# A change to a kernel

A Trainium2 kernel in Tile. Each change is traced through the code before it is run; then its result is given, and at the end why.

## The inputs

The reference program's inputs, by name, type and shape:

~~~text
x: float32 [12500, 128]
src: int32 [212500]
dst: int32 [212500]
edge_weight: float32 [212500]
L0_gnn_W1: float32 [128, 128]
L0_gnn_att_src1: float32 [4, 32]
L0_gnn_att_dst1: float32 [4, 32]
L0_gnn_bias1: float32 [128]
L0_gnn_W2: float32 [128, 128]
L0_gnn_att_src2: float32 [4, 32]
L0_gnn_att_dst2: float32 [4, 32]
L0_gnn_bias2: float32 [128]
L1_gnn_Wm: float32 [257, 128]
L1_gnn_bm: float32 [128]
L1_gnn_W1: float32 [256, 128]
L1_gnn_b1: float32 [128]
L1_gnn_W2: float32 [128, 128]
L1_gnn_b2: float32 [128]
~~~

## The kernel

This version passes the check below.

~~~python
from contextlib import ExitStack
import numpy as np
import concourse.bass as bass
import concourse.tile as tile
from concourse import mybir
from concourse._compat import with_exitstack
from concourse.bass import ds
F32 = mybir.dt.float32
I32 = mybir.dt.int32
BF = mybir.dt.bfloat16
AF = mybir.ActivationFunctionType
ALU = mybir.AluOpType
PSUM = bass.MemoryType.PSUM
DRAM = bass.MemoryType.DRAM
P = 128
N = 12500
E = 212500
H = 4
C = 32
T = 16
S = T * P
Q = 2024
NW = -(-E // Q)
NT = -(-N // P) + 1
NPAD = NT * P
FRONT = P
NCH = -(-E // S)
EPAD = -(-(FRONT + NCH * S + S + 2 * T) // P) * P
TAIL = 20000
BIG = 1.0e30
ROW = P + 2 * H
GROUPS = [1, 2, 4, 4, 4, 15, 15, 15, 15, 15, 15]
EARLY = 4
CHUNK = 6
ASIDE = {-1: [3, 2, 2, 2], 0: [2, 1, 1, 1, 1, 1, 1, 1, 1], 1: [1] * 16}
GAT = [0, 1, 0, 1, 0, 1, -1, -1, 0, 1, -1, 0, 1, 1, -1, 1]
GAT_TAIL = {-1: [0, 1, 0, 1, 0, 1, 0, 1, 0], 0: [1, 1, 2, 2, 2, 1, 1, 1, 1, 1]}
SAGE = [1, 0, 1, 0, 0, 1, 0, 0, -1, 0, -1, 0]
@with_exitstack
def body(ctx, tc, xT, xpad, src, dst, ew, W1, W1T, att, bias1, W2, W2T, bias2, Wm, bm, Wu, b1, Wo, b2, out):
    nc = tc.nc
    assert sum(GROUPS) == NW
    cst = ctx.enter_context(tc.tile_pool(name="cst", bufs=1))
    res = ctx.enter_context(tc.tile_pool(name="res", bufs=1))
    gp = ctx.enter_context(tc.tile_pool(name="gp", bufs=4))
    b2p = ctx.enter_context(tc.tile_pool(name="b2p", bufs=2))
    b6p = ctx.enter_context(tc.tile_pool(name="b6p", bufs=6))
    xp = ctx.enter_context(tc.tile_pool(name="xp", bufs=5))
    sp = ctx.enter_context(tc.tile_pool(name="sp", bufs=3))
    dp = ctx.enter_context(tc.tile_pool(name="dp", bufs=1, space=DRAM))
    ps = ctx.enter_context(tc.tile_pool(name="ps", bufs=2, space=PSUM))
    ps1 = ctx.enter_context(tc.tile_pool(name="ps1", bufs=1, space=PSUM))
    tab1 = dp.tile([NPAD, ROW], F32, name="tab1")
    tab2 = dp.tile([NPAD, ROW], F32, name="tab2")
    ytab = dp.tile([NPAD, P], F32, name="ytab")
    zctab = dp.tile([NPAD, 2 * P], F32, name="zctab")
    nc.scalar.preload_act_table_set("natural_log_exp_and_others")
    later = []
    def around(ap, off, n):
        return bass.AP(tensor=ap.tensor, offset=ap.offset + off, ap=[[T, P], [1, n]])
    def wtile(name, ap, shape, now=False):
        t = cst.tile(shape, F32, name=name)
        if now:
            nc.scalar.dma_start(t, ap)
        else:
            later.append((t, ap))
        return t
    def brow(name, ap):
        return wtile(name, bass.AP(tensor=ap.tensor, offset=ap.offset, ap=[[0, P], [1, P]]), [P, P])
    srcs = res.tile([P, NW, T], I32, name="srcs")
    nc.sync.dma_start(srcs[:, 0, :], around(src, FRONT, T))
    look = cst.tile([NW, 2, P + 1], I32, name="look")
    nc.sync.dma_start(look, bass.AP(tensor=dst.tensor, offset=dst.offset + FRONT - P,
                                    ap=[[Q, NW], [Q, 2], [1, P + 1]]))
    w1t = wtile("w1t", W1T, [P, P], True)
    attc = wtile("attc", att, [P, 4], True)
    w1e = cst.tile([P, ROW], F32, name="w1e")
    nc.scalar.dma_start(w1e[:, :P], W1)
    iota1 = cst.tile([P, P], F32, name="iota1")
    nc.gpsimd.iota(iota1, pattern=[[1, P]], base=1, channel_multiplier=0,
                   allow_small_or_imprecise_dtypes=True)
    pcol = cst.tile([P, 1], F32, name="pcol")
    nc.gpsimd.iota(pcol, pattern=[[0, 1]], base=1, channel_multiplier=1,
                   allow_small_or_imprecise_dtypes=True)
    qcol = cst.tile([P, 1], F32, name="qcol")
    nc.gpsimd.iota(qcol, pattern=[[0, 1]], base=0, channel_multiplier=Q,
                   allow_small_or_imprecise_dtypes=True)
    bmask = cst.tile([P, H], F32, name="bmask")
    nc.vector.memset(bmask, 0.0)
    for h in range(H):
        nc.vector.memset(bmask[h * C:(h + 1) * C, h:h + 1], 1.0)
    ident = cst.tile([P, P], F32, name="ident")
    nc.vector.tensor_scalar(ident, iota1, pcol, None, op0=ALU.is_equal)
    identb = cst.tile([P, P], BF, name="identb")
    nc.vector.tensor_copy(identb, ident)
    ones = cst.tile([P, P], F32, name="ones")
    nc.vector.memset(ones, 1.0)
    eps = cst.tile([P, 1], F32, name="eps")
    nc.vector.memset(eps, 1e-5)
    masks = cst.tile([P, 2], I32, name="masks")
    nc.vector.memset(masks[:, 0:1], -(1 << 8))
    nc.vector.memset(masks[:, 1:2], -(1 << 16))
    csm = []
    csl = []
    for i in range(2):
        t = cst.tile([H, P + 1], F32, name=f"csm{i}")
        nc.vector.memset(t[:, 0:1], -BIG)
        csm.append(t)
        t = cst.tile([P, P + 1], F32, name=f"csl{i}")
        nc.vector.memset(t[:, 0:1], -BIG)
        csl.append(t)
    def attention_columns(wt, we, k):
        amat = cst.tile([P, 2, H], F32, name=f"amat{k}")
        for i in range(2):
            nc.vector.tensor_scalar(amat[:, i, :], bmask, attc[:, k + i:k + i + 1], None, op0=ALU.mult)
        pa = ps1.tile([P, 512], F32, name="pa", tag="fin")
        nc.tensor.matmul(pa[:, :2 * H], wt, amat.rearrange("p a h -> p (a h)"), start=True, stop=True)
        nc.vector.tensor_copy(we[:, P:], pa[:, :2 * H])
    attention_columns(w1t, w1e, 0)
    nz = cst.tile([NW, 1], F32, name="nz")
    nc.vector.tensor_scalar(nz, pcol[:NW], 1.0, None, op0=ALU.is_gt)
    nwf = cst.tile([NW, 2], F32, name="nwf")
    nc.vector.tensor_tensor(nwf[:, 0:1], look[:, 0, P:], nz, op=ALU.mult)
    same = cst.tile([NW, 2, P], F32, name="same")
    nc.vector.tensor_tensor(same, look[:, :, :P], look[:, :, P:].to_broadcast([NW, 2, P]), op=ALU.is_equal)
    delta = cst.tile([NW, 2], F32, name="delta")
    nc.vector.tensor_reduce(delta, same, axis=mybir.AxisListType.X, op=ALU.add)
    wreg = cst.tile([NW, 2], I32, name="wreg")
    nc.vector.tensor_copy(wreg[:, 0:1], nwf[:, 0:1])
    nc.vector.tensor_tensor(wreg[:, 1:2], qcol[:NW], delta[:, 0:1], op=ALU.subtract)
    nwm1 = cst.tile([NW, 1], F32, name="nwm1")
    nc.vector.tensor_scalar(nwm1, nwf[:, 0:1], -1.0, None, op0=ALU.add)
    pnb = ps1.tile([P, 512], F32, name="pnb", tag="acc")
    nc.tensor.matmul(pnb[:, :NW], nwm1.to_broadcast([NW, P]), ident[:NW, :NW], start=True, stop=True)
    nbc = cst.tile([P, NW], F32, name="nbc")
    nc.vector.tensor_copy(nbc, pnb[:, :NW])
    flags = cst.tile([P, 3 + len(GROUPS)], F32, name="flags")
    nc.vector.memset(flags, 0.0)
    nc.vector.tensor_scalar(nwf[:, 1:2], look[:, 1, P:], float(N), None, op0=ALU.min)
    nc.vector.tensor_tensor(flags[:NW, 0:1], nwf[:, 1:2], nwf[:, 0:1], op=ALU.subtract)
    nc.vector.tensor_scalar(flags[:NW, 0:1], flags[:NW, 0:1], float(P), None, op0=ALU.is_gt)
    nc.vector.tensor_tensor(flags[:NW, 1:2], delta[:, 0:1], delta[:, 1:2], op=ALU.subtract)
    nc.vector.tensor_scalar(flags[:NW, 1:2], flags[:NW, 1:2], float(S - Q), None, op0=ALU.is_gt)
    nc.vector.tensor_scalar(flags[:NW, 2:3], delta[:, 0:1], float(P - 1), None, op0=ALU.is_gt)
    def reg(w, i, lo, hi, after):
        if w == 0:
            return 0
        with ExitStack() as st:
            if after is not None:
                st.enter_context(tc.issue_after(after.ins))
            return nc.sync.value_load(wreg[w:w + 1, i:i + 1], min_val=lo, max_val=hi)
    stored = []
    fetched = []
    def node_reg(w):
        return reg(w, 0, 0, N - 1, stored[-2] if len(stored) > 1 else None)
    def base_reg(w):
        return reg(w, 1, w * Q - P, w * Q, fetched[-3] if len(fetched) > 2 else None)
    class Window:
        pass
    every = {n: res.tile([P, NW, T], F32, name=n) for n in ("dl1", "dle", "neg", "isend", "leadn")}
    every["dlc"] = res.tile([P, NW], F32, name="dlc")
    every["u"] = res.tile([P, NW], F32, name="u")
    def edges(o, d, k, last=None):
        cur, prv, nxt = d[:, :, 1:T + 1], d[:, :, 0:T], d[:, :, 2:T + 2]
        shp = [P, k, T]
        nc.vector.tensor_tensor(o["isend"], cur, nxt, op=ALU.not_equal)
        if last is not None:
            nc.vector.tensor_tensor(o["isend"][:, 0, T - 1:], o["isend"][:, 0, T - 1:], last, op=ALU.max)
        nc.vector.tensor_tensor(o["neg"], cur, prv, op=ALU.is_equal)
        nc.vector.tensor_scalar(o["neg"], o["neg"], -1.0, BIG, op0=ALU.add, op1=ALU.mult)
        nc.vector.memset(o["neg"][:, :, 0:1], -BIG)
        lead = b2p.tile([P, max(GROUPS), T], F32, name="lead")[:, :k]
        nc.vector.tensor_tensor(lead, cur, d[:, :, 0:1].to_broadcast(shp), op=ALU.is_equal)
        nc.vector.tensor_scalar(o["leadn"], lead, -1.0, BIG, op0=ALU.add, op1=ALU.mult)
        u = o["u"]
        nc.vector.scalar_tensor_tensor(u, o["isend"][:, :, T - 1], -1.0, lead[:, :, T - 1],
                                       op0=ALU.add, op1=ALU.mult)
        nc.vector.scalar_tensor_tensor(u, u, 1.0, lead[:, :, 0], op0=ALU.add, op1=ALU.mult)
    def labels(o, d, k, before):
        nc.vector.tensor_tensor(o["dl1"], d[:, :, 1:T + 1], before[:, :, None].to_broadcast([P, k, T]),
                                op=ALU.subtract)
        nc.vector.tensor_tensor(o["dle"], o["dl1"], o["isend"], op=ALU.mult)
        nc.vector.tensor_tensor(o["dlc"], o["u"], o["dl1"][:, :, 0], op=ALU.mult)
    starts = [(gi, sum(GROUPS[:gi]), k) for gi, k in enumerate(GROUPS)]
    waiting = []
    def load_edges(gi, w0, k):
        d18 = b2p.tile([P, max(GROUPS), T + 2], I32, name="d18")
        for w in range(w0, w0 + k):
            r = FRONT + base_reg(w)
            if w:
                nc.sync.dma_start(srcs[:, w, :], around(src, r, T))
            fetched.append(nc.sync.dma_start(d18[:, w - w0, :], around(dst, r - 1, T + 2)))
        waiting.append((gi, w0, k, d18))
    def make_ready():
        gi, w0, k, d18 = waiting.pop(0)
        d = d18[:, :k]
        ws = slice(w0, w0 + k)
        o = {n: a[:, ws] for n, a in every.items()}
        edges(o, d, k)
        labels(o, d, k, nbc[:, ws])
        fall = b2p.tile([P, max(GROUPS), T], F32, name="fall")[:, :k]
        nc.vector.tensor_tensor(fall, d[:, :, 0:T], d[:, :, 1:T + 1], op=ALU.is_gt)
        nc.vector.tensor_reduce(flags[:, 3 + gi:4 + gi], fall, axis=mybir.AxisListType.XY, op=ALU.add)
    def more(w):
        if waiting:
            make_ready()
        for s in starts[2:]:
            if starts[s[0] - 1][1] == w:
                load_edges(*s)
    def window(w):
        o = Window()
        o.w = w
        o.src = srcs[:, w]
        o.dl1, o.dle, o.neg, o.isend, o.leadn = (every[n][:, w] for n in ("dl1", "dle", "neg", "isend", "leadn"))
        o.dlc = every["dlc"][:, w:w + 1]
        return o
    def own(layer, w, table):
        nr = node_reg(w)
        hn = b6p.tile([P, ROW], F32, name="hn")
        nc.sync.dma_start(hn, table[ds(nr, P), :])
        xn = None
        if layer == 2:
            xn = b6p.tile([P, P], F32, name="xn")
            nc.sync.dma_start(xn, xpad[ds(nr, P), :])
        return nr, hn, xn
    load_edges(*starts[0])
    hns = cst.tile([P, EARLY, ROW], F32, name="hns")
    first = []
    def load_own(w):
        nr = node_reg(w)
        nc.sync.dma_start(hns[:, w, :P], xpad[ds(nr, P), :])
        first.append((nr, hns[:, w], None))
    load_own(0)
    load_edges(*starts[1])
    for w in range(1, EARLY):
        load_own(w)
    make_ready()
    make_ready()
    chunks = [slice(k, min(k + CHUNK, NT)) for k in range(0, NT, CHUNK)]
    xcs = []
    def load_x(queue):
        c = chunks[len(xcs)]
        xc = xp.tile([P, CHUNK * P], F32, name="xc")
        queue.dma_start(xc[:, :(c.stop - c.start) * P], xT[:, c.start * P:c.stop * P])
        xcs.append(xc)
    for _ in range(5):
        load_x(nc.scalar)
    def table1():
        for ci, c in enumerate(chunks):
            n = c.stop - c.start
            st = sp.tile([P, CHUNK, ROW], F32, name="st")
            for k0 in range(0, n, 3):
                pt = ps.tile([P, 512], F32, name="pt", tag=("rt", "pe")[k0 // 3 % 2])
                for k in range(3):
                    nc.tensor.matmul(pt[:, k * ROW:(k + 1) * ROW], xcs[ci][:, (k0 + k) * P:(k0 + k + 1) * P], w1e,
                                     start=True, stop=True)
                to = st[:, k0:k0 + 3].rearrange("p k r -> p (k r)")
                if k0:
                    nc.vector.tensor_copy(to, pt[:, :3 * ROW])
                else:
                    nc.scalar.activation(to, pt[:, :3 * ROW], AF.Copy)
                if k0 + 3 == n:
                    kept = nc.sync.dma_start(tab1[c.start * P:c.stop * P, :].rearrange("(k p) r -> p k r", p=P), st[:, :n])
                    if len(xcs) < len(chunks):
                        load_x(nc.sync)
                if ci == 8 and not k0:
                    attention_columns(w2t, w2e, 2)
                yield
        with tc.issue_after(kept.ins):
            for a in later:
                nc.sync.dma_start(*a)
    w2t = wtile("w2t", W2T, [P, P], True)
    w2e = cst.tile([P, ROW], F32, name="w2e")
    nc.scalar.dma_start(w2e[:, :P], W2)
    bias1c = wtile("bias1c", bias1.rearrange("(p o) -> p o", o=1), [P, 1], True)
    bias2b = brow("bias2b", bias2)
    bmr = wtile("bmr", bm.rearrange("(o p) -> o p", o=1), [1, P])
    b2r = wtile("b2r", b2.rearrange("(o p) -> o p", o=1), [1, P])
    wwb = brow("wwb", Wm[2 * P:2 * P + 1, :])
    wsd = wtile("wsd", Wm[0:2 * P, :].rearrange("(k p) f -> p k f", p=P), [P, 2, P])
    wu = wtile("wu", Wu.rearrange("(k p) f -> p k f", p=P), [P, 2, P])
    wo = wtile("wo", Wo, [P, P])
    b1c = wtile("b1c", b1.rearrange("(p o) -> p o", o=1), [P, 1])
    zrow = b2p.tile([P, 2 * P], F32, name="zrow", tag="zc")
    nc.vector.memset(zrow, 0.0)
    for k in range(2):
        rows = slice(NPAD - (k + 1) * P, NPAD - k * P)
        later += [(tab2[rows, :], zrow[:, :ROW]), (ytab[rows, :], zrow[:, :P]), (zctab[rows, :], zrow)]
    def gather(table, win, n):
        g = gp.tile([P, T, ROW], F32, name="g")
        for t in range(T):
            nc.gpsimd.indirect_dma_start(
                out=g[:, t, :n], out_offset=None, in_=table,
                in_offset=bass.IndirectOffsetOnAxis(ap=win.src[:, t:t + 1], axis=0))
        return g
    def split(x7, n):
        v = x7.rearrange("p s h t -> p s (h t)") if len(x7.shape) > 3 else x7
        vi = v.bitcast(I32)
        nc.vector.tensor_tensor(vi[:, 1:3], vi[:, 0:1].to_broadcast([P, 2, n]),
                                masks[:, :, None].to_broadcast([P, 2, n]), op=ALU.bitwise_and)
        nc.vector.tensor_tensor(v[:, 3:7:3], v[:, 0:2], v[:, 1:3], op=ALU.subtract)
        return v.bitcast(BF)[:, 0:7:3, 1::2]
    def onehot(r, of, t0, t1):
        k = t1 - t0
        nc.vector.tensor_tensor(r[:, t0:t1], iota1[:, None, :].to_broadcast([P, k, P]),
                                of[:, t0:t1, None].to_broadcast([P, k, P]), op=ALU.is_equal)
    def layernorm(o, r):
        st6 = b2p.tile([P, 6], F32, name="st6")
        nc.vector.bn_stats(st6, r)
        mv = b2p.tile([P, 2], F32, name="mv")
        nc.vector.bn_aggr(mv, st6)
        y = b2p.tile([P, 1], F32, name="y")
        nc.scalar.activation(y, mv[:, 1:2], AF.Ln, bias=eps)
        nc.scalar.activation(y, y, AF.Exp, scale=-0.5)
        v = b2p.tile([P, 1], F32, name="v")
        nc.vector.tensor_scalar(v, mv[:, 1:2], 1e-5, None, op0=ALU.add)
        a = b2p.tile([P, 1], F32, name="nr")
        nc.vector.scalar_tensor_tensor(a, y, y, v, op0=ALU.mult, op1=ALU.mult)
        nc.vector.tensor_scalar(a, a, -0.5, 1.5, op0=ALU.mult, op1=ALU.add)
        nc.vector.tensor_tensor(y, y, a, op=ALU.mult)
        nc.vector.tensor_scalar(o, r, mv[:, 0:1], y, op0=ALU.subtract, op1=ALU.mult)
    def transposed(x, name, func=AF.Copy, **kw):
        pt = ps1.tile([P, 512], F32, name="p" + name, tag="fin")
        nc.tensor.transpose(pt[:, :P], x, ident)
        o = b2p.tile([P, P], F32, name=name)
        nc.scalar.activation(o, pt[:, :P], func, **kw)
        return o
    def self_logits(es, hn):
        z0 = b6p.tile([P, H], F32, name="z0")
        nc.vector.tensor_tensor(z0, hn[:, P:P + H], hn[:, P + H:P + 2 * H], op=ALU.add)
        nc.vector.scalar_tensor_tensor(es, z0, 0.2, z0, op0=ALU.mult, op1=ALU.max)
    def attend(win, g, hn, state=None):
        ax = b6p.tile([P, 7, H], F32, name="ax")
        nc.scalar.activation(ax[:, 0], hn[:, P + H:P + 2 * H], AF.Copy)
        ad3 = split(ax, H)
        if state is None:
            m0 = b6p.tile([P, H], F32, name="es")
            self_logits(m0, hn)
            o0 = hn[:, :P]
        else:
            m0, o0 = state[:, P + H:], state[:, :P]
        yield
        rb = b2p.tile([P, T, P], BF, name="rb")
        rt = b2p.tile([P, T, P], BF, name="rt")
        for q in range(0, T, 8):
            onehot(rb, win.dl1, q, q + 8)
            pt = ps.tile([P, 8, P], BF, name="ptr", tag="rt")
            for t in range(8):
                nc.tensor.transpose(pt[:, t, :], rb[:, q + t, :], identb)
            nc.scalar.activation(rt[:, q:q + 8, :].rearrange("p t e -> p (t e)"),
                                 pt.rearrange("p t e -> p (t e)"), AF.Copy)
            yield
        sm = ps.tile([P, 4, P], F32, name="sm", tag="sm")
        nc.tensor.transpose(sm[:H, 0, :], win.leadn[:, T - 1:].to_broadcast([P, H]), ident)
        p1 = ps.tile([P, T, 3 * H], F32, name="p1", tag="pe")
        for t in range(T):
            nc.tensor.matmul(p1[:, t, :], rt[:, t, :], ad3, start=True, stop=True)
        pas = b2p.tile([H, P], F32, name="pas")
        nc.scalar.activation(pas, sm[:H, 0, :], AF.Copy)
        n64 = b6p.tile([P, H, T], F32, name="n64")
        nc.scalar.activation(n64, win.neg[:, None, :].to_broadcast([P, H, T]), AF.Copy)
        fx = b2p.tile([P, 7, H + 1, T], F32, name="fx")
        nc.scalar.activation(fx[:, 0, H], win.isend, AF.Copy)
        r = b2p.tile([P, T, P], F32, name="r")
        nc.scalar.activation(r.rearrange("p t e -> p (t e)"), rb.rearrange("p t e -> p (t e)"), AF.Copy)
        yield
        z = b2p.tile([P, H, T], F32, name="z")
        nc.vector.tensor_reduce(z.rearrange("p h t -> p t h"), p1.rearrange("p t (k h) -> p t h k", k=3),
                                axis=mybir.AxisListType.X, op=ALU.add)
        nc.vector.tensor_tensor(z, z, g[:, :, P:P + H].rearrange("p t h -> p h t"), op=ALU.add)
        e = b2p.tile([P, H, T], F32, name="e")
        zf, ef = z.rearrange("p h t -> p (h t)"), e.rearrange("p h t -> p (h t)")
        nc.vector.scalar_tensor_tensor(ef, zf, 0.2, zf, op0=ALU.mult, op1=ALU.max)
        f = b2p.tile([P, H, T], F32, name="f")
        nc.vector.tensor_tensor_scan(f.rearrange("p h t -> p (h t)"),
                                     n64.rearrange("p h t -> p (h t)"), ef, -BIG,
                                     op0=ALU.add, op1=ALU.max)
        nc.tensor.transpose(sm[:H, 1, :], f[:, :, T - 1], ident)
        yield
        cs = csm[win.w % 2]
        nc.vector.tensor_tensor_scan(cs[:, 1:], pas, sm[:H, 1, :], -BIG, op0=ALU.add, op1=ALU.max)
        nc.tensor.transpose(sm[:, 2, :H], cs[:, :P], ident[:H, :H])
        yield
        t1 = b2p.tile([P, H, T], F32, name="t1")
        nc.vector.tensor_tensor(t1, sm[:, 2, :H, None].to_broadcast([P, H, T]),
                                win.leadn[:, None, :].to_broadcast([P, H, T]), op=ALU.add)
        nc.vector.tensor_tensor(t1, t1, f, op=ALU.max)
        nc.vector.tensor_tensor(fx[:, 0, :H], t1, win.isend[:, None, :].to_broadcast([P, H, T]), op=ALU.mult)
        f3 = split(fx, (H + 1) * T)
        m3 = sm[:, 3, :3 * (H + 1)]
        for t in range(T):
            nc.tensor.matmul(m3, rb[:, t, :], f3[:, :, t::T], start=(t == 0), stop=(t == T - 1),
                             skip_group_check=True)
        yield
        hb = b6p.tile([P, 1], F32, name="hb")
        nc.vector.tensor_scalar(hb, m3[:, H:H + 1], -1.0, BIG, op0=ALU.add, op1=ALU.mult)
        m = b6p.tile([P, H], F32, name="m")
        nc.vector.tensor_reduce(m, m3.rearrange("p (k h) -> p h k", k=3)[:, :H],
                                axis=mybir.AxisListType.X, op=ALU.add)
        mxs = b6p.tile([P, 7, H], F32, name="mxs")
        mx = mxs[:, 0]
        nc.vector.scalar_tensor_tensor(mx, m, hb, m0, op0=ALU.add, op1=ALU.max)
        mx3 = split(mxs, H)
        p2 = ps.tile([P, T, 3 * H], F32, name="p2", tag="pe")
        for t in range(T):
            nc.tensor.matmul(p2[:, t, :], rt[:, t, :], mx3, start=True, stop=True)
        yield
        p2v = b2p.tile([P, H, T], F32, name="p2v")
        nc.vector.tensor_reduce(p2v.rearrange("p h t -> p t h"), p2.rearrange("p t (k h) -> p t h k", k=3),
                                axis=mybir.AxisListType.X, op=ALU.add)
        d = b2p.tile([P, H, T], F32, name="d")
        nc.vector.tensor_tensor(d, e, p2v, op=ALU.min)
        nc.vector.tensor_tensor(d, d, p2v, op=ALU.subtract)
        nc.scalar.activation(g[:, :, P:P + H], d.rearrange("p h t -> p t h"), AF.Exp)
        yield
        gh = g[:, :, :P].rearrange("p t (h c) -> p t h c", h=H)
        acc = ps1.tile([P, 512], F32, name="acc", tag="acc")
        def weigh(t0, t1):
            nc.vector.tensor_tensor(gh[:, t0:t1], gh[:, t0:t1],
                                    g[:, t0:t1, P:P + H, None].to_broadcast([P, t1 - t0, H, C]), op=ALU.mult)
        def add(t0, t1):
            for t in range(t0, t1):
                nc.tensor.matmul(acc[:, :P + H], r[:, t, :], g[:, t, :P + H], start=(t == 0), stop=False,
                                 skip_group_check=True)
        so = b2p.tile([P, P + H], F32, name="so")
        w0 = so[:, P:]
        nc.vector.tensor_tensor(w0, m0, mx, op=ALU.subtract)
        nc.scalar.activation(w0, w0, AF.Exp)
        weigh(0, 4)
        weigh(4, 8)
        add(0, 2)
        yield
        weigh(8, 12)
        weigh(12, T)
        add(2, 6)
        yield
        nc.vector.tensor_tensor(so[:, :P].rearrange("p (h c) -> p h c", h=H),
                                o0.rearrange("p (h c) -> p h c", h=H),
                                w0[:, :, None].to_broadcast([P, H, C]), op=ALU.mult)
        if state is not None:
            nc.vector.tensor_tensor(w0, w0, state[:, P:P + H], op=ALU.mult)
        add(6, 10)
        yield
        add(10, T)
        nc.tensor.matmul(acc[:, :P + H], ident, so, start=False, stop=True, skip_group_check=True)
        yield acc, mx
    def row_of_2(acc, nr):
        o = normalised(acc)
        yield
        ot = transposed(o, "ot", AF.Relu, bias=bias1c)
        yield
        pf = ps1.tile([P, 512], F32, name="pf", tag="fin")
        nc.tensor.matmul(pf[:, :ROW], ot, w2e, start=True, stop=True)
        row = b2p.tile([P, ROW], F32, name="row")
        nc.scalar.activation(row, pf[:, :ROW], AF.Copy)
        stored.append(nc.sync.dma_start(tab2[ds(nr, P), :], row))
        yield
    def row_of_3(acc, nr, xn):
        o = normalised(acc)
        yield
        nc.vector.tensor_tensor(o, o, bias2b, op=ALU.add)
        nc.vector.scalar_tensor_tensor(o, o, 0.0, xn, op0=ALU.max, op1=ALU.add)
        zc = b2p.tile([P, 3, P], F32, name="zc")
        layernorm(zc[:, 0, :], o)
        yield
        zt = transposed(zc[:, 0, :], "zt")
        pf = ps1.tile([P, 512], F32, name="pf", tag="fin")
        nc.tensor.matmul(pf[:, :2 * P], zt, wsd.rearrange("p k f -> p (k f)"), start=True, stop=False,
                         skip_group_check=True)
        nc.tensor.matmul(pf[:, :P], ones[:1], bmr, start=False, stop=True, skip_group_check=True)
        nc.scalar.activation(zc[:, 1:].rearrange("p k f -> p (k f)"), pf[:, :2 * P], AF.Copy)
        nc.sync.dma_start(ytab[ds(nr, P), :], zc[:, 2, :])
        stored.append(nc.sync.dma_start(zctab[ds(nr, P), :], zc[:, :2].rearrange("p k f -> p (k f)")))
        yield
    def normalised(acc):
        den = b6p.tile([P, H], F32, name="den")
        nc.vector.tensor_scalar(den, acc[:, P:P + H], 1e-16, None, op0=ALU.add)
        nc.vector.reciprocal(den, den)
        o = b2p.tile([P, P], F32, name="o")
        nc.vector.tensor_tensor(o.rearrange("p (h c) -> p h c", h=H),
                                acc[:, :P].rearrange("p (h c) -> p h c", h=H),
                                den[:, :, None].to_broadcast([P, H, C]), op=ALU.mult)
        return o
    def message(win, g, t):
        nc.vector.scalar_tensor_tensor(g[:, t, :P], wwb, win.ew[:, t:t + 1], g[:, t, :P],
                                       op0=ALU.mult, op1=ALU.add)
    def running(win, g, t):
        if t + 1 < T:
            message(win, g, t + 1)
        if t:
            nc.vector.scalar_tensor_tensor(g[:, t, :P], g[:, t - 1, :P], win.neg[:, t:t + 1], g[:, t, :P],
                                           op0=ALU.add, op1=ALU.max)
    def largest(win, g, fresh=True):
        nc.scalar.activation(g[:, :, P], ones[:, :T], AF.Copy)
        pm = ps.tile([P, 4, P], F32, name="pm", tag="rt")
        nc.tensor.matmul(pm[:, 0, :], win.leadn[:, T - 1:].to_broadcast([P, P]), ident, start=True, stop=True)
        pas = b2p.tile([P, P], F32, name="pasl")
        nc.scalar.activation(pas, pm[:, 0, :], AF.Copy)
        rc = b2p.tile([P, 1, P], F32, name="rc")
        onehot(rc, win.dlc, 0, 1)
        re = b2p.tile([P, T, P], F32, name="re", tag="r")
        onehot(re, win.dle, 0, 8)
        yield
        onehot(re, win.dle, 8, T)
        yield
        acc = ps1.tile([P, 512], F32, name="acc", tag="acc")
        if fresh:
            message(win, g, 0)
        for t in range(T):
            if fresh:
                running(win, g, t)
            nc.tensor.matmul(acc[:, :P + 1], re[:, t, :], g[:, t, :P + 1], start=(t == 0), stop=(t == T - 1),
                             skip_group_check=True)
            if t % 4 == 3:
                yield
        pc = ps.tile([P, 4, P], F32, name="pc", tag="sm")
        nc.tensor.transpose(pc[:, 0, :], g[:, T - 1, :P], ident)
        yield
        cs = csl[win.w % 2]
        nc.vector.tensor_tensor_scan(cs[:, 1:], pas, pc[:, 0, :], -BIG, op0=ALU.add, op1=ALU.max)
        nc.tensor.transpose(pc[:, 1, :], cs[:, :P], ident)
        yield
        ci = b2p.tile([P, P + 1], F32, name="ci")
        nc.scalar.activation(ci[:, P:], ones[:, :1], AF.Copy)
        nc.scalar.activation(ci[:, :P], pc[:, 1, :], AF.Copy)
        nc.tensor.matmul(pc[:, 2:4, :].rearrange("p k f -> p (k f)")[:, :P + 1], rc[:, 0, :], ci,
                         start=True, stop=True)
        a = b2p.tile([P, P + 1], F32, name="a")
        nc.scalar.activation(a, acc[:, :P + 1], AF.Copy)
        yield
        hb = b6p.tile([P, 1], F32, name="hbl")
        nc.vector.tensor_scalar(hb, pc[:, 3, 0:1], -1.0, BIG, op0=ALU.add, op1=ALU.mult)
        nc.vector.scalar_tensor_tensor(a[:, :P], pc[:, 2, :], hb, a[:, :P], op0=ALU.add, op1=ALU.max)
        yield a
    def row_of_out(a, zc, nr):
        nc.vector.scalar_tensor_tensor(a[:, :P], zc[:, 1, :], a[:, P:], a[:, :P], op0=ALU.mult, op1=ALU.add)
        zt = transposed(zc[:, 0, :], "ztl")
        at = transposed(a[:, :P], "at")
        yield
        ph = ps1.tile([P, 512], F32, name="ph", tag="fin")
        nc.tensor.matmul(ph[:, :P], wu[:, 0, :], zt, start=True, stop=False)
        nc.tensor.matmul(ph[:, :P], wu[:, 1, :], at, start=False, stop=True)
        ht = b2p.tile([P, P], F32, name="ht")
        nc.scalar.activation(ht, ph[:, :P], AF.Relu, bias=b1c)
        po = ps1.tile([P, 512], F32, name="po", tag="fin")
        nc.tensor.matmul(po[:, :P], ones[:1], b2r, start=True, stop=False)
        nc.tensor.matmul(po[:, :P], ident, zc[:, 0, :], start=False, stop=False)
        nc.tensor.matmul(po[:, :P], ht, wo, start=False, stop=True)
        yield
        rr = b2p.tile([P, P], F32, name="rr")
        layernorm(rr, po[:, :P])
        stored.append(nc.sync.dma_start(out[ds(nr, P), :], rr))
        yield
    def run(order, tail, fetch, stages, before=lambda w: None, aside=()):
        got, live, n = {}, {}, dict.fromkeys(ASIDE, 0)
        for i in range(-3, NW + 2):
            if i + 3 < NW:
                got[i + 3] = fetch(i + 3)
            for lag in tail.get(i - NW, order):
                w = i - lag
                if 0 <= w < NW:
                    if w not in live:
                        before(w)
                        live[w] = stages(w, got.pop(w))
                    next(live[w], None)
                    if i in ASIDE and aside:
                        for _ in range(ASIDE[i][n[i]] if n[i] < len(ASIDE[i]) else 0):
                            next(aside, None)
                        n[i] += 1
        for gen in live.values():
            assert next(gen, live) is live
    def own_z(w):
        nr = node_reg(w)
        et = b6p.tile([P, T], F32, name="et")
        fetched.append(nc.sync.dma_start(et, around(ew, FRONT + base_reg(w), T)))
        zc = b6p.tile([P, 2, P], F32, name="zcl")
        nc.sync.dma_start(zc.rearrange("p k f -> p (k f)"), zctab[ds(nr, P), :])
        return nr, zc, et
    def to_h(x, k):
        def turned(k0):
            m = min(3, k - k0)
            px = ps.tile([P, 512], F32, name="px", tag="rt")
            for i in range(m):
                nc.tensor.transpose(px[:, i * P:(i + 1) * P], x[:, k0 + i, :P], ident)
            xt = b2p.tile([P, 3 * P], F32, name="xt")[:, :m * P]
            nc.scalar.activation(xt, px[:, :m * P], AF.Copy)
            return xt
        nxt = turned(0)
        for k0 in range(0, k, 3):
            m = min(3, k - k0)
            xt, nxt = nxt, turned(k0 + 3) if k0 + 3 < k else None
            ph = ps.tile([P, 512], F32, name="phx", tag="pe")
            for i in range(m):
                nc.tensor.matmul(ph[:, i * ROW:(i + 1) * ROW], xt[:, i * P:(i + 1) * P], w1e,
                                 start=True, stop=True)
            nc.vector.tensor_copy(x[:, k0:k0 + m, :], ph[:, :m * ROW].rearrange("p (k r) -> p k r", r=ROW))
    def gat(layer, w, table, mine):
        nr, hn, xn = mine
        win = window(w)
        early = layer == 1 and w < EARLY
        g = gather(xpad, win, P) if early else gather(table, win, ROW)
        if early and w == 1:
            to_h(hns[:, 1:], EARLY - 1)
        for i, step in enumerate(attend(win, g, hn)):
            if step is None:
                yield
            if early and i == 2:
                to_h(g, T)
        acc, _ = step
        yield
        yield from row_of_2(acc, nr) if layer == 1 else row_of_3(acc, nr, xn)
    def sage(w, mine):
        nr, zc, et = mine
        win = window(w)
        win.ew = et
        for step in largest(win, gather(ytab, win, P)):
            if step is None:
                yield
        yield from row_of_out(step, zc, nr)
    with tc.manual_schedule(engines={mybir.EngineType.DVE, mybir.EngineType.PE, mybir.EngineType.Activation}):
        aside = table1()
        for _ in range(3):
            next(aside)
        to_h(hns[:, :1], 1)
        run(GAT, GAT_TAIL, lambda w: first[w] if w < EARLY else own(1, w, tab1), lambda w, mine: gat(1, w, tab1, mine), more, aside)
        run(GAT, GAT_TAIL, lambda w: own(2, w, tab2), lambda w, mine: gat(2, w, tab2, mine))
        run(SAGE, {}, own_z, sage)
    bad = cst.tile([P, 2], F32, name="bad")
    nc.vector.tensor_reduce(bad[:, 0:1], flags, axis=mybir.AxisListType.X, op=ALU.add)
    pb = ps1.tile([P, 512], F32, name="pb", tag="fin")
    nc.tensor.matmul(pb[:, :1], ones, bad[:, 0:1], start=True, stop=True)
    nc.vector.tensor_scalar(bad[:, 1:2].bitcast(I32), pb[:, :1], 1.0, None, op0=ALU.min)
    esrc = dp.tile([EPAD, 1], I32, name="esrc")
    edst = dp.tile([EPAD, 1], I32, name="edst")
    eew = dp.tile([EPAD, 1], F32, name="eew")
    count = dp.tile([NPAD, 1], F32, name="count")
    rank = dp.tile([EPAD, 1], F32, name="rank")
    states = [dp.tile([NPAD, P + 2 * H], F32, name=f"state{i}") for i in (1, 2)]
    states.append(dp.tile([NPAD, P + 1], F32, name="state3"))
    def column(name, ap, dtype):
        t = b2p.tile([P, 1], dtype, name=name)
        nc.sync.dma_start(t, ap.rearrange("(p o) -> p o", o=1) if len(ap.shape) == 1 else ap)
        return t
    def take(name, table, k):
        t = b2p.tile([P, 1], F32, name=name)
        nc.gpsimd.indirect_dma_start(out=t, out_offset=None, in_=table,
                                     in_offset=bass.IndirectOffsetOnAxis(ap=k, axis=0))
        return t
    def put(table, k, t):
        nc.gpsimd.indirect_dma_start(out=table, out_offset=bass.IndirectOffsetOnAxis(ap=k, axis=0),
                                     in_=t, in_offset=None)
    def sort():
        for to, of in ((edst, dst), (esrc, src), (eew, ew)):
            nc.sync.dma_start(to.rearrange("(p k) o -> p (k o)", p=P), of.rearrange("(p k) -> p k", p=P))
        rows = count.rearrange("(k p) o -> k (p o)", p=P)
        n = b2p.tile([P, P], F32, name="n", tag="o")
        nc.vector.memset(n, 0.0)
        nc.sync.dma_start(rows, n[:NT])
        with tc.For_i(FRONT, FRONT + NCH * S, P) as i:
            d = column("d1", dst[ds(i, P)], I32)
            k = b2p.tile([P, 1], I32, name="k1")
            nc.vector.tensor_scalar(k, d, float(NPAD - 1), None, op0=ALU.min)
            kf = b2p.tile([P, 1], F32, name="kf")
            nc.vector.tensor_copy(kf, k)
            before = take("before", count, k)
            pk = ps1.tile([P, 512], F32, name="pk", tag="fin")
            nc.tensor.matmul(pk[:, :P], kf.to_broadcast([P, P]), ident, start=True, stop=True)
            eq = b2p.tile([P, 2, P], F32, name="eq", tag="zc")
            nc.vector.tensor_scalar(eq[:, 0, :], pk[:, :P], kf, None, op0=ALU.is_equal)
            nc.vector.scalar_tensor_tensor(eq[:, 1, :], iota1, pcol, eq[:, 0, :], op0=ALU.is_lt, op1=ALU.mult)
            more = b2p.tile([P, 2], F32, name="more")
            nc.vector.tensor_reduce(more, eq, axis=mybir.AxisListType.X, op=ALU.add)
            nc.vector.tensor_tensor(more, more, before.to_broadcast([P, 2]), op=ALU.add)
            put(count, k, more[:, 0:1])
            nc.sync.dma_start(rank[ds(i, P), :], more[:, 1:2])
        c = b2p.tile([P, P], F32, name="c", tag="o")
        nc.sync.dma_start(c[:NT], rows)
        upto = b2p.tile([P, P], F32, name="upto", tag="ot")
        nc.vector.tensor_tensor_scan(upto[:NT], ones[:NT], c[:NT], 0.0, op0=ALU.mult, op1=ALU.add)
        nc.vector.tensor_tensor(c[:NT], upto[:NT], c[:NT], op=ALU.subtract)
        later = b2p.tile([P, P], F32, name="later", tag="zt")
        nc.vector.tensor_scalar(later, iota1, pcol, None, op0=ALU.is_gt)
        pk = ps1.tile([P, 512], F32, name="pk", tag="fin")
        nc.tensor.matmul(pk[:NT, :1], later[:NT, :NT], upto[:NT, P - 1:], start=True, stop=True)
        nc.vector.tensor_scalar(c[:NT], c[:NT], pk[:NT, :1], float(FRONT), op0=ALU.add, op1=ALU.add)
        nc.sync.dma_start(rows, c[:NT])
        with tc.For_i(FRONT, FRONT + NCH * S, P) as i:
            d = column("d1", dst[ds(i, P)], I32)
            s = column("s1", src[ds(i, P)], I32)
            e = column("e1", ew[ds(i, P)], F32)
            k = b2p.tile([P, 1], I32, name="k1")
            nc.vector.tensor_scalar(k, d, float(NPAD - 1), None, op0=ALU.min)
            first = take("before", count, k)
            of = column("of", rank[ds(i, P), :], F32)
            to = b2p.tile([P, 1], I32, name="to")
            nc.vector.tensor_tensor(to, first, of, op=ALU.add)
            put(edst, to, d)
            put(esrc, to, s)
            put(eew, to, e)
    def chunks(table, width, once, each):
        with tc.For_i(0, NCH, 1) as c:
            r = FRONT + c * S
            d18 = b2p.tile([P, max(GROUPS), T + 2], I32, name="d18")
            nc.sync.dma_start(d18[:, 0, :], around(edst, r - 1, T + 2))
            nc.sync.dma_start(srcs[:, 0, :], around(esrc, r, T))
            et = b6p.tile([P, T], F32, name="et")
            nc.sync.dma_start(et, around(eew, r, T))
            lohi = b2p.tile([P, 2], I32, name="lohi")
            nc.sync.dma_start(lohi, bass.AP(tensor=edst.tensor, offset=edst.offset + r - 1,
                                            ap=[[0, P], [S, 2]]))
            nc.vector.tensor_scalar(lohi, lohi, 0.0, float(NPAD - 1), op0=ALU.max, op1=ALU.min)
            nc.vector.tensor_scalar(lohi, lohi, 7, None, op0=ALU.arith_shift_right)
            nc.vector.tensor_scalar(nbc[:, 0:1], lohi[:, 0:1], float(P), -1.0, op0=ALU.mult, op1=ALU.add)
            nc.vector.tensor_scalar(lohi[:, 1:2], lohi[:, 1:2], 1.0, None, op0=ALU.add)
            o = {n: a[:, 0:1] for n, a in every.items()}
            edges(o, d18[:, :1], 1, ident[:, P - 1:])
            win = window(0)
            win.ew = et
            g = gather(table, win, width)
            once(win, g)
            b0 = nc.values_load(lohi[0:1, 0:1], min_val=0, max_val=NT - 1)
            b1 = nc.values_load(lohi[0:1, 1:2], min_val=1, max_val=NT)
            with tc.For_i(b0, b1, 1) as b:
                labels(o, d18[:, :1], 1, nbc[:, 0:1])
                nc.vector.tensor_scalar(nbc[:, 0:1], nbc[:, 0:1], float(P), None, op0=ALU.add)
                each(win, g, b * P)
    def rows_at(name, ap, nr, width):
        t = b6p.tile([P, width], F32, name=name)
        nc.sync.dma_start(t, ap[ds(nr, P), :])
        return t
    def gat_general(layer):
        table, keep = (tab1, tab2)[layer - 1], states[layer - 1]
        with tc.For_i(0, NPAD, P) as nr:
            hn = rows_at("hn", table, nr, ROW)
            st = b2p.tile([P, P + 2 * H], F32, name="gst")
            nc.vector.tensor_copy(st[:, :P], hn[:, :P])
            nc.vector.memset(st[:, P:P + H], 1.0)
            self_logits(st[:, P + H:], hn)
            nc.sync.dma_start(keep[ds(nr, P), :], st)
        def each(win, g, nr):
            hn = rows_at("hn", table, nr, ROW)
            old = b2p.tile([P, P + 2 * H], F32, name="gst")
            nc.sync.dma_start(old, keep[ds(nr, P), :])
            g2 = gp.tile([P, T, ROW], F32, name="g2", tag="g")
            nc.scalar.activation(g2, g, AF.Copy)
            for step in attend(win, g2, hn, old):
                pass
            acc, mx = step
            new = b2p.tile([P, P + 2 * H], F32, name="gst2")
            nc.vector.tensor_copy(new[:, :P + H], acc[:, :P + H])
            nc.vector.tensor_copy(new[:, P + H:], mx)
            nc.sync.dma_start(keep[ds(nr, P), :], new)
            for _ in (row_of_2(acc, nr) if layer == 1 else
                      row_of_3(acc, nr, rows_at("xn", xpad, nr, P))):
                pass
        chunks(table, ROW, lambda win, g: None, each)
    def sage_general():
        keep = states[2]
        zs = b2p.tile([P, P + 1], F32, name="a")
        nc.vector.memset(zs[:, :P], -BIG)
        nc.vector.memset(zs[:, P:], 0.0)
        with tc.For_i(0, NPAD, P) as nr:
            nc.sync.dma_start(keep[ds(nr, P), :], zs)
        def once(win, g):
            message(win, g, 0)
            for t in range(T):
                running(win, g, t)
        def each(win, g, nr):
            old = b2p.tile([P, P + 1], F32, name="ci")
            nc.sync.dma_start(old, keep[ds(nr, P), :])
            zc = rows_at("zcl", zctab, nr, 2 * P).rearrange("p (k f) -> p k f", f=P)
            for a in largest(win, g, fresh=False):
                pass
            no = b6p.tile([P, 1], F32, name="hb")
            nc.vector.tensor_scalar(no, a[:, P:], -1.0, BIG, op0=ALU.add, op1=ALU.mult)
            nc.vector.scalar_tensor_tensor(old[:, :P], a[:, :P], no, old[:, :P], op0=ALU.add, op1=ALU.max)
            nc.vector.tensor_tensor(old[:, P:], old[:, P:], a[:, P:], op=ALU.max)
            nc.sync.dma_start(keep[ds(nr, P), :], old)
            nc.vector.tensor_scalar(a[:, :P], old[:, :P], old[:, P:], None, op0=ALU.mult)
            nc.vector.tensor_copy(a[:, P:], old[:, P:])
            for _ in row_of_out(a, zc, nr):
                pass
        chunks(ytab, P, once, each)
    with tc.If(nc.values_load(bad[0:1, 1:2].bitcast(I32), min_val=0, max_val=1) > 0):
        sort()
        gat_general(1)
        gat_general(2)
        sage_general()
def kernel(x, src, dst, edge_weight, L0_gnn_W1, L0_gnn_att_src1, L0_gnn_att_dst1, L0_gnn_bias1, L0_gnn_W2,
           L0_gnn_att_src2, L0_gnn_att_dst2, L0_gnn_bias2, L1_gnn_Wm, L1_gnn_bm, L1_gnn_W1, L1_gnn_b1,
           L1_gnn_W2, L1_gnn_b2):
    import concourse.bacc as bacc
    from concourse.bass_utils import run_bass_kernel_spmd
    x, src, dst, edge_weight = (np.asarray(a) for a in (x, src, dst, edge_weight))
    def padded(a, fill_front, fill_tail):
        f = np.full((FRONT,), fill_front, a.dtype)
        t = np.full((EPAD - FRONT - E,), fill_tail, a.dtype)
        return np.concatenate([f, a, t])
    xp = np.concatenate([x, np.zeros((NPAD - N, P), x.dtype)])
    arrays = {
        "xT": np.ascontiguousarray(xp.T),
        "xpad": xp,
        "src": padded(src, 0, 0),
        "dst": padded(dst, -1, TAIL),
        "ew": padded(edge_weight, 0, 0),
        "W1": np.asarray(L0_gnn_W1),
        "W1T": np.ascontiguousarray(np.asarray(L0_gnn_W1).T),
        "att": np.stack([np.asarray(a).reshape(P) for a in
                         (L0_gnn_att_src1, L0_gnn_att_dst1, L0_gnn_att_src2, L0_gnn_att_dst2)], 1),
        "bias1": np.asarray(L0_gnn_bias1),
        "W2": np.asarray(L0_gnn_W2),
        "W2T": np.ascontiguousarray(np.asarray(L0_gnn_W2).T),
        "bias2": np.asarray(L0_gnn_bias2),
        "Wm": np.asarray(L1_gnn_Wm),
        "bm": np.asarray(L1_gnn_bm),
        "Wu": np.asarray(L1_gnn_W1),
        "b1": np.asarray(L1_gnn_b1),
        "Wo": np.asarray(L1_gnn_W2),
        "b2": np.asarray(L1_gnn_b2),
    }
    nc = bacc.Bacc("TRN2", target_bir_lowering=False, num_devices=1)
    feed, args = {}, {}
    for name, a in arrays.items():
        feed[f"in_{name}_dram"] = a
        args[name] = nc.dram_tensor(f"in_{name}_dram", a.shape, mybir.dt.from_np(a.dtype),
                                    kind="ExternalInput").ap()
    args["out"] = nc.dram_tensor("out_dram", (NPAD, P), F32, kind="ExternalOutput").ap()
    with tile.TileContext(nc) as tc:
        body(tc, **args)
    r = run_bass_kernel_spmd(nc, [feed], core_ids=[0])
    return r.results[0]["out_dram"][:N]
~~~

## The check

Each version is built for the chip and then run in the instruction-level simulator with its race detector on. The run must end, and the outputs must be finite and agree with the reference within bounds. A version can fail by a data race, a semaphore race, a deadlock, NaN or inf, wrong values, a read of memory that it has not written, or a refusal by the build. The simulator fills memory that was never written with NaN and refuses most reads of bytes that still belong to an earlier tile. Tile gives a tile its slot at its first write; tiles of one tag take their slots in the order in which the code first writes them, while other ready work may be reordered; a deadlock over slots is found when the kernel is built.

## Change 1, to the kernel above

~~~diff
--- before.py
+++ after.py
@@ -30,11 +30,15 @@
 BIG = 1.0e30
 ROW = P + 2 * H
 GROUPS = [1, 2, 4, 4, 4, 15, 15, 15, 15, 15, 15]
-EARLY = 4
+EARLY = 3
 CHUNK = 6
-ASIDE = {-1: [3, 2, 2, 2], 0: [2, 1, 1, 1, 1, 1, 1, 1, 1], 1: [1] * 16}
+LAG = 1
+FINACC = True
+TAGS = ('fin', 'acc') if FINACC else ('rt', 'pe')
+ASIDE = {-1: [4, 4, 4, 4], 0: [2]*8}
 GAT = [0, 1, 0, 1, 0, 1, -1, -1, 0, 1, -1, 0, 1, 1, -1, 1]
-GAT_TAIL = {-1: [0, 1, 0, 1, 0, 1, 0, 1, 0], 0: [1, 1, 2, 2, 2, 1, 1, 1, 1, 1]}
+GAT_TAIL2 = {-1: [1,1,0,1,0,1,0,1,1,0,1,0], 0: [1]*8}
+GAT_TAIL = {-1: [1,1,0,1,0,1,0,1,1,0,1,0], 0: [1]*8}
 SAGE = [1, 0, 1, 0, 0, 1, 0, 0, -1, 0, -1, 0]
 @with_exitstack
 def body(ctx, tc, xT, xpad, src, dst, ew, W1, W1T, att, bias1, W2, W2T, bias2, Wm, bm, Wu, b1, Wo, b2, out):
@@ -246,26 +250,35 @@
     for _ in range(5):
         load_x(nc.scalar)
     def table1():
-        for ci, c in enumerate(chunks):
+        def products():
+            for ci, c in enumerate(chunks):
+                st = sp.tile([P, CHUNK, ROW], F32, name="st")
+                for k0 in range(0, c.stop - c.start, 3):
+                    pt = (ps1 if FINACC else ps).tile([P, 512], F32, name="pt", tag=TAGS[k0 // 3 % 2])
+                    for k in range(3):
+                        nc.tensor.matmul(pt[:, k * ROW:(k + 1) * ROW], xcs[ci][:, (k0 + k) * P:(k0 + k + 1) * P],
+                                         w1e, start=True, stop=True)
+                    yield ci, c, k0, st, pt
+        todo = products()
+        ahead = [next(todo) for _ in range(LAG)]
+        while ahead:
+            p = next(todo, None)
+            if p:
+                ahead.append(p)
+            ci, c, k0, st, pt = ahead.pop(0)
             n = c.stop - c.start
-            st = sp.tile([P, CHUNK, ROW], F32, name="st")
-            for k0 in range(0, n, 3):
-                pt = ps.tile([P, 512], F32, name="pt", tag=("rt", "pe")[k0 // 3 % 2])
-                for k in range(3):
-                    nc.tensor.matmul(pt[:, k * ROW:(k + 1) * ROW], xcs[ci][:, (k0 + k) * P:(k0 + k + 1) * P], w1e,
-                                     start=True, stop=True)
-                to = st[:, k0:k0 + 3].rearrange("p k r -> p (k r)")
-                if k0:
-                    nc.vector.tensor_copy(to, pt[:, :3 * ROW])
-                else:
-                    nc.scalar.activation(to, pt[:, :3 * ROW], AF.Copy)
-                if k0 + 3 == n:
-                    kept = nc.sync.dma_start(tab1[c.start * P:c.stop * P, :].rearrange("(k p) r -> p k r", p=P), st[:, :n])
-                    if len(xcs) < len(chunks):
-                        load_x(nc.sync)
-                if ci == 8 and not k0:
-                    attention_columns(w2t, w2e, 2)
-                yield
+            to = st[:, k0:k0 + 3].rearrange("p k r -> p (k r)")
+            if k0:
+                nc.vector.tensor_copy(to, pt[:, :3 * ROW])
+            else:
+                nc.scalar.activation(to, pt[:, :3 * ROW], AF.Copy)
+            if k0 + 3 == n:
+                kept = nc.sync.dma_start(tab1[c.start * P:c.stop * P, :].rearrange("(k p) r -> p k r", p=P), st[:, :n])
+                if len(xcs) < len(chunks):
+                    load_x(nc.sync)
+            if ci == 8 and not k0:
+                attention_columns(w2t, w2e, 2)
+            yield
         with tc.issue_after(kept.ins):
             for a in later:
                 nc.sync.dma_start(*a)
@@ -554,14 +567,15 @@
     def run(order, tail, fetch, stages, before=lambda w: None, aside=()):
         got, live, n = {}, {}, dict.fromkeys(ASIDE, 0)
         for i in range(-3, NW + 2):
-            if i + 3 < NW:
-                got[i + 3] = fetch(i + 3)
+            for w in range(len(got), min(i + 4, NW)):
+                if not aside or w < EARLY or i not in ASIDE:
+                    got[w] = fetch(w)
             for lag in tail.get(i - NW, order):
                 w = i - lag
                 if 0 <= w < NW:
                     if w not in live:
                         before(w)
-                        live[w] = stages(w, got.pop(w))
+                        live[w] = stages(w, got[w])
                     next(live[w], None)
                     if i in ASIDE and aside:
                         for _ in range(ASIDE[i][n[i]] if n[i] < len(ASIDE[i]) else 0):
@@ -623,7 +637,7 @@
             next(aside)
         to_h(hns[:, :1], 1)
         run(GAT, GAT_TAIL, lambda w: first[w] if w < EARLY else own(1, w, tab1), lambda w, mine: gat(1, w, tab1, mine), more, aside)
-        run(GAT, GAT_TAIL, lambda w: own(2, w, tab2), lambda w, mine: gat(2, w, tab2, mine))
+        run(GAT, GAT_TAIL2, lambda w: own(2, w, tab2), lambda w, mine: gat(2, w, tab2, mine))
         run(SAGE, {}, own_z, sage)
     bad = cst.tile([P, 2], F32, name="bad")
     nc.vector.tensor_reduce(bad[:, 0:1], flags, axis=mybir.AxisListType.X, op=ALU.add)
~~~

### Trace

1. The diff, hunk by hunk.
- Constants: `EARLY` 4→3, new `LAG`, `FINACC` and `TAGS=('fin','acc')`. `ASIDE` loses key 1 and becomes `{-1: [4,4,4,4], 0: [2]*8}`. There are new tail orders for `run`. `EARLY` also sizes `hns`.
- `table1`: the product matmuls move to an inner generator `products`. The PSUM tile `pt` moves from pool `ps` (tags rt/pe, 2 slots) to `ps1` (tags fin/acc, 1 slot). One product is issued ahead of its evacuation.
- `run`: the fetch is held back while the table is being made, and `got.pop(w)` becomes `got[w]`.
- Layer 2 uses `GAT_TAIL2`, which has the same content as `GAT_TAIL`.

2. Constants. N=12500 gives NT = 98+1 = 99. `chunks` has 17 entries, sixteen of 6 and a last one of 3, so `products` yields 16·2+1 = 33 times. NW = ceil(212500/2024) = 105, and `GROUPS` sums to 1+2+12+90 = 105, so the assert holds.

3. Does the new `table1` evacuate every product? Priming makes `ahead=[p0]`. The first `next` issues p1's matmuls, pops p0, copies it and yields. Trip j issues p(j+1) and copies p(j). On trip 33 `next(todo, None)` is None, p32 is popped, and `ahead` is empty afterwards. That makes 33 yields, and the 34th `next` runs the `later` DMAs. p32 has ci=16, k0=0, n=3, so `k0 + 3 == n` holds and `kept` is the last store. Nothing is dropped.

4. Is `xcs[ci]` present when the lookahead product reads it? Five chunks are loaded first. Popping (c,3) appends chunk c+5. Product (5,0) is issued in the trip that pops (4,3); by then chunks 0–3 have appended, giving 9 entries. The last append is at c=11 (17 entries), long before product (16,0). Each load refills the `xp` slot of chunk c after both of that chunk's products are written in the code, so its slot wait points backwards.

5. Does the single slot per tag hold up with a lag of 1? The tags run fin, acc, fin, acc, …, and (16,0) takes fin after (15,3) in acc. Trip j: p(j+1) written in the other tag, p(j) copied. Trip j+1: p(j+2) needs p(j)'s slot, and p(j)'s copy stands earlier in the code. DVE, PE and Activation keep the written order under `manual_schedule`, so PE waits only on an earlier copy, with no cycle. Three products fill 3·136 = 408 of 512 fp32, one bank. Each matmul is its own group on disjoint columns, so clearing the bank's bits harms nothing, as the Trainium skill's PSUM page describes (bits are cleared, not data).

6. One product stays unevacuated across each yield but the last. Can any other writer of fin or acc get in between?
- `attention_columns(w2t, w2e, 2)` takes fin when (8,0) is popped. (8,0) sat in fin and its Activation copy is written just before; the outstanding product is (8,3) in acc. `pa` gets fin after the copy, and (9,0) gets fin after `pa`'s DVE copy. With `not k0` this closes.
- The start: `pa` of layer 1 and `pnb` are both copied out before `table1` begins.
- `to_h` uses rt and pe only.
- `attend` and `row_of_2` use acc and fin; this needs the step count below.

7. Steps of `gat`: `attend` yields None 12 times (1; 2 in the q loop; then after p1, after f, after cs, after m3, after p2, after Exp, and three with `add`). Then come the bare `yield` and three in `row_of_2`, total 16. `acc` is first written in step 10. At i=-1 the order `GAT` has four -1 entries, so window 0 does steps 1–4. At i=0 there are five 0 entries (steps 5–9) and four -1 entries (window 1, steps 1–4). Step 10 of window 0 falls at i=1, so no `attend` or `row_of_2` tile meets an outstanding product provided the table has ended by then.

8. Has it ended? Calls: 3 before `run`, then 4·4 = 16 at i=-1, giving 19. At i=0 there are 9 window steps; the first eight carry 2 each, giving 35. The 34th call ends the generator and the 35th returns None. So all tab1 stores and the `later` DMAs are written by the end of i=0.

9. Could tab1 be read before its stores are in the code, so that no dependency is recorded? Fetches: i=-3 gives w=0, i=-2 w=1, i=-1 w=2, all below 3 and from `first`, which has three entries. i=0 proposes w=3; `aside` is a generator (truthy) and 0 is in `ASIDE`, so it is skipped and `len(got)` stays 3. i=1 fetches 3 and 4, after all stores. Windows 1 and 2 start at i=0 and i=1 with `early` true and gather `xpad`. Window 3 starts at i=2, finds `got[3]`, and gathers tab1. All tab1 reads follow all its writes in the code, and Tile orders them.

10. Without pop, `len(got)` serves as a counter: i=2 fetches 5, and so on to 104. Do kept Python references hold slots? Tile's release depends on a tile's accessors, so no. For `hn` with 6 slots, fetches up to i+3 and a window ending at i+1 leave at most windows i-1 to i+3, five live. The deferred pair at i=1 stays inside that.

11. `EARLY=3` in `to_h(hns[:, 1:], 2)`: m=2, `px` gets 256 columns, `xt` is `[:, :256]`, `phx` gets 272 columns, and the copy goes to `x[:, 0:2, :]`. The shapes agree. `hns[:, 1:3, :P]` is loaded by `load_own(1)` and `load_own(2)`, and window 0 goes through the separate `to_h(hns[:, :1], 1)`.

12. Are edge labels of window 3 ready? `more(1)` loads group 2 (windows 3–6) because `starts[1][1]` is 1, and `more(2)` makes it ready at i=1. Window 3 begins at i=2. This closes.

13. Tail at i=104: seven 1s and five 0s. Window 103: 4+5+7 = 16. Window 104: 4 at i=103, 5 at i=104, then `[1]*8` at i=105; seven finish it and the eighth meets the default None. At i=106 the default order gives w=105, 106 or 107, all out of range. `assert next(gen, live) is live` holds. The tail acc uses: window 103 writes acc first and normalises at the eighth entry; window 104 reaches acc only at i=105. With two windows live, the two-slot tags suffice.

14. Could the earlier `later` DMAs damage tab2? The zero rows are written in i=0, and window 0's `tab2` store is step 16 at i=1. The order is zeros, then rows, and Tile records the overlap. `w2e[:, P:]` is filled on call 17 (p16), before its first use at i=1. `bias1c` is loaded at once.

15. Weighing. No fault was found. The riskiest new access is the lone fin/acc slot under a product issued ahead; `if ci == 8 and not k0` and the 35 calls before step 10 of window 0 close it. The next is tab1 read too early, closed by `if not aside or w < EARLY or i not in ASIDE`. The forecast is a pass.

Verdict before the run: it passes the check (chance of passing: 90 in 100).

### Result

The version passed the check.

## Why change 1 passed

A near version deadlocked:

~~~text
DeadlockException: Deadlock detected!
Tile pt_979 (needed by I-980, InstMatmult from kernel.py::258) is waiting for a slot of tag 'acc' of pool 'ps1' (bufs=1); all of that tag's slots are held by acc_971.
If the tiles on a line above must be live at the same time, raise bufs= for their tag or give some of them another tag.
  line 840, in kernel: with tile.TileContext(nc) as tc:
~~~

From that version to this one:

~~~diff
--- before.py
+++ after.py
@@ -31,12 +31,13 @@
 ROW = P + 2 * H
 GROUPS = [1, 2, 4, 4, 4, 15, 15, 15, 15, 15, 15]
-EARLY = 4
+EARLY = 3
 CHUNK = 6
 LAG = 1
 FINACC = True
 TAGS = ('fin', 'acc') if FINACC else ('rt', 'pe')
-ASIDE = {-1: [3, 3, 3, 2], 0: [1,1,1,1,1,2,2,2,2], 1:[1]*16}
+ASIDE = {-1: [4, 4, 4, 4], 0: [2]*8}
 GAT = [0, 1, 0, 1, 0, 1, -1, -1, 0, 1, -1, 0, 1, 1, -1, 1]
-GAT_TAIL = {-1: [0, 1, 0, 1, 0, 1, 0, 1, 0], 0: [1, 1, 2, 2, 2, 1, 1, 1, 1, 1]}
+GAT_TAIL2 = {-1: [1,1,0,1,0,1,0,1,1,0,1,0], 0: [1]*8}
+GAT_TAIL = {-1: [1,1,0,1,0,1,0,1,1,0,1,0], 0: [1]*8}
 SAGE = [1, 0, 1, 0, 0, 1, 0, 0, -1, 0, -1, 0]
 @with_exitstack
@@ -567,6 +568,7 @@
         got, live, n = {}, {}, dict.fromkeys(ASIDE, 0)
         for i in range(-3, NW + 2):
-            if i + 3 < NW:
-                got[i + 3] = fetch(i + 3)
+            for w in range(len(got), min(i + 4, NW)):
+                if not aside or w < EARLY or i not in ASIDE:
+                    got[w] = fetch(w)
             for lag in tail.get(i - NW, order):
                 w = i - lag
@@ -574,5 +576,5 @@
                     if w not in live:
                         before(w)
-                        live[w] = stages(w, got.pop(w))
+                        live[w] = stages(w, got[w])
                     next(live[w], None)
                     if i in ASIDE and aside:
@@ -636,5 +638,5 @@
         to_h(hns[:, :1], 1)
         run(GAT, GAT_TAIL, lambda w: first[w] if w < EARLY else own(1, w, tab1), lambda w, mine: gat(1, w, tab1, mine), more, aside)
-        run(GAT, GAT_TAIL, lambda w: own(2, w, tab2), lambda w, mine: gat(2, w, tab2, mine))
+        run(GAT, GAT_TAIL2, lambda w: own(2, w, tab2), lambda w, mine: gat(2, w, tab2, mine))
         run(SAGE, {}, own_z, sage)
     bad = cst.tile([P, 2], F32, name="bad")
~~~

The tightest place is the single `ps1` slot per tag. `table1` takes its products from `fin` and `acc` and always issues one ahead of its copy, while `attend` takes `acc` in step 10 of a window and last reads it in step 14, in `normalised`.

What keeps it right is `ASIDE = {-1: [4, 4, 4, 4], 0: [2]*8}`. The table needs 34 calls, 33 yields and the end; 3 + 16 + 16 = 35 calls fall before i=1, where window 0 first reaches step 10. No product and no attention accumulator ever want the slot together. Another sharer, `attention_columns(w2t, w2e, 2)`, takes `fin` under `if ci == 8 and not k0`, when the outstanding product is in `acc`.

The near version had `0: [1,1,1,1,1,2,2,2,2], 1:[1]*16`: 3 + 11 + 13 = 27 calls before i=1. Call 28 leaves product 28 in `fin`; window 0's step 10 then takes `acc`. Call 29 needs `acc` for product 29, likely `pt_979`, which is written before `acc_971` is finished and read. With the PE order kept, the product waits for a release that stands behind it. The message names that pair of tiles and `bufs=1`. The rule, a slot is freed only after its tile's accessors, is Tile's; the message shows only that `acc_971` still holds the slot.

On a chip. No chip run of this version is shown, and a pass in the simulator leaves that open.

The trace in hindsight. Steps 5 to 8 decided it: one slot per tag, acc first written in step 10, and the table ended by call 34 of 35 inside i=0. The near version's message bears this out.

Step 14 is false in "Tile records the overlap" for window 0's store: the zeros go to rows 12,416 to 12,671 (`NPAD` is 12,672) and window 0 stores rows 0 to 127, so there is nothing to order. Step 3's "On trip 33" clashes with its own "Trip j issues p(j+1) and copies p(j)", which puts p32 at trip 32; its 33 yields are right.

Step 5 leans on `manual_schedule` keeping written order, whose code is left out; the pass agrees with it.

To carry over. When side work interleaved by a step table is moved onto single-slot PSUM tags that the main pipeline also uses, count its calls and check that it ends before the pipeline's first write of that tag.
